# A change to a kernel

A Trainium2 kernel in raw Bass. Each change is traced through the code before it is run; then its result is given, and at the end why.

## The inputs

The reference program's inputs, by name, type and shape:

~~~text
L0_attn_x: float32 [16, 256, 128]
L0_attn_w_qkv: float32 [128, 384]
L0_attn_w_out: float32 [128, 128]
L0_attn_b_out: float32 [128]
L0_attn_proj: float32 [16, 8, 32]
L0_ffn_router_w: float32 [8, 128]
L0_ffn_router_b: float32 [8]
L0_ffn_temperature: float32 [1]
L0_ffn_wg: float32 [8, 128, 256]
L0_ffn_wp: float32 [8, 128, 256]
L0_ffn_wo: float32 [8, 256, 128]
~~~

## The kernel

This version passes the check below. Parts that the changes do not touch are left out, as marked.

~~~python
from contextlib import ExitStack
import concourse.bass as bass
from concourse import mybir
F32 = mybir.dt.float32
F32R = mybir.dt.float32r
I32 = mybir.dt.int32
ALU = mybir.AluOpType
ACT = mybir.ActivationFunctionType
AX_X = mybir.AxisListType.X
P = 128
LN_EPS = 1e-5
DEN_EPS = 1e-6
GATE_EPS = 1e-8
SINKHORN_ITERS = 3
SQRT_TABLE = "sqrt_and_others"
EXP_LN_TABLE = "natural_log_exp_and_others"
def build_program(nc, x, wqT, wkT, wv, w_out, b_out, proj, router_wT, router_b, temperature, w_expert, out):
    D = wv.shape[0]
    NT = x.shape[1] // D
    NB = NT // 2
    HEADS, F = 16, proj.shape[1]
    HD = D // HEADS
    E = router_wT.shape[1]
    FF = w_expert.shape[2] // 3
    FC = FF // P
    FEAT = HEADS * F
    CH = FEAT // P
    HC = HEADS // CH
    VC = HC * HD
    AUG = VC + HC
    TOPK = 2
    ST = 256
    SLOT_TILES = (NT * P * TOPK - E) // ST + E
    LOOP = 6
    GROUP = 4
    NG = NT // GROUP
    RING = 8
    BY_ACT = 2
    LOOP_FROM = 2
    LINKS = 8
    LAST_LINKS = 3
    EARLY = 8
    slots_x = nc.dram_tensor("slots_x", [SLOT_TILES * ST, D], F32, kind="Internal").ap()
    slots_y = nc.dram_tensor("slots_y", [SLOT_TILES * ST, D], F32, kind="Internal").ap()
    with ExitStack() as ctx:
        def sb(name, shape, dt=F32):
            return ctx.enter_context(nc.sbuf_tensor(name, shape, dt))
        def sem(name):
            return ctx.enter_context(nc.semaphore(name))
# ... lines 50 to 59 left out
        acc = sb("acc", [P, NT, D])
# ... lines 61 to 88 left out
        W = NT * E
# ... lines 90 to 100 left out
        weight = [sb(f"weight{k}", [P, NT]) for k in range(TOPK)]
# ... lines 102 to 119 left out
        y_back = sb("y_back", [P, RING, TOPK, D])
        bank = [ctx.enter_context(nc.psum_tensor(f"bank{i}", [P, 512], F32)) for i in range(8)]
        V_BANK, Z_BANK, QT_BANK, KV_BANK, ROUTE_BANK = 0, 1, 5, 6, 7
        ND = CH * AUG
        x_landed = [sem(f"x_landed{g}") for g in range(NG)]
        feature_weights_landed, weights_landed, zeros_landed = (
            sem(n) for n in ("feature_weights_landed", "weights_landed", "zeros_landed"))
        zeros_set, consts_set, ident_set, chunk_mask_set = (
            sem(n) for n in ("zeros_set", "consts_set", "ident_set", "chunk_mask_set"))
        stats_done, moments_done, std_done, rstd_done, shift_done = (
            sem(n) for n in ("stats_done", "moments_done", "std_done", "rstd_done", "shift_done"))
        xn_by_dve, xn_by_act = sem("xn_by_dve"), sem("xn_by_act")
        xnT_ready, xnT_copied, scores_ready, base_added = (
            sem(n) for n in ("xnT_ready", "xnT_copied", "scores_ready", "base_added"))
        diag_ready, w_feat_ready, w_feat_copied = sem("diag_ready"), sem("w_feat_ready"), sem("w_feat_copied")
        xT_staged = [sem(f"xT_staged{i}") for i in range(2)]
        z_ready, z_negmax, z_shifted, feat_ready = (
            sem(n) for n in ("z_ready", "z_negmax", "z_shifted", "feat_ready"))
        v_ready, v_copied, kv_ready, kv_masked = (sem(n) for n in ("v_ready", "v_copied", "kv_ready", "kv_masked"))
        qT_ready, qT_copied, nd_ready, den_step, att_ready = (
            sem(n) for n in ("qT_ready", "qT_copied", "nd_ready", "den_step", "att_ready"))
        attT_ready, attT_copied, proj_ready, acc_added = (
            sem(n) for n in ("attT_ready", "attT_copied", "proj_ready", "acc_added"))
        route_step = sem("route_step")
        row_shifted, row_exped, row_summed, row_lned, row_normed = (
            sem(n) for n in ("row_shifted", "row_exped", "row_summed", "row_lned", "row_normed"))
        cols_in, col_maxed, col_summed, col_lned, col_normed, rows_in = (
            sem(n) for n in ("cols_in", "col_maxed", "col_summed", "col_lned", "col_normed", "rows_in"))
        gates_exped, mask_ready, counts_ready, slots_ready, experts_ready = (
            sem(n) for n in ("gates_exped", "mask_ready", "counts_ready", "slots_ready", "experts_ready"))
        scattered = sem("scattered")
        w_landed = [sem(f"w_landed{i}") for i in range(LOOP)]
        rows_landed = [sem(f"rows_landed{i}") for i in range(2)]
        y_stored = [sem(f"y_stored{i}") for i in range(2)]
        w_high_ready, w_low_ready, xT_high_ready, xT_low_ready = (
            sem(n) for n in ("w_high_ready", "w_low_ready", "xT_high_ready", "xT_low_ready"))
        xT_ready, up_ready, relu_done, hidden_ready, y_ready, y_copied = (
            sem(n) for n in ("xT_ready", "up_ready", "relu_done", "hidden_ready", "y_ready", "y_copied"))
        gathered = [sem(f"gathered{i}") for i in range(RING)]
        row_added = [sem(f"row{k}_added") for k in range(TOPK)]
        out_stored = sem("out_stored")
        N_FEATURE_WEIGHTS, N_WEIGHTS = 4, 5
        def routing_tile(j):
            return (j % 2) * NB + j // 2
        def by_tile(t):
            return t[:, :].rearrange("p (i e) -> p i e", e=E)
        def wide(t, n):
            return t[:, :].unsqueeze(2).broadcast_to([P, t.shape[1], n])
        def over_tiles(t, n):
            return t[:, :].unsqueeze(1).broadcast_to([P, n, t.shape[1]])
        def qT_bank(h, route):
            return QT_BANK if h == 0 or route else ROUTE_BANK
        def late(v, n):
            return not isinstance(v, int) or v >= n
        def attend_early(engine, step):
            step(-1, -1, 1, back=False, tail=False, route=True)
            step(0, 0, 0, tail=False, route=True)
            for b in range(1, LOOP_FROM):
                step(b, b // 2, b % 2)
            with engine.Fori(LOOP_FROM // 2, EARLY // 2) as i:
                step(2 * i, i, 0)
                step(2 * i + 1, i, 1)
        def attend_late(step):
            for b in range(EARLY, NB + 1):
                step(b, b // 2, b % 2, front=b + 1 < NB, back=b < NB)
        def ahead(n, q, r):
            return LOOP * q + r + n, q + (r + n) // LOOP, (r + n) % LOOP
        def before(q, r):
            return LOOP // 2 * q + r // 2
        def exists(k):
            return not isinstance(k, int) or k < SLOT_TILES
        def experts(engine, step):
            for k in range(LOOP):
                step(k // LOOP, k % LOOP)
            last = (SLOT_TILES - LOOP + 1) // LOOP
            with engine.Fori(1, last) as q:
                for r in range(LOOP):
                    step(q, r)
            for k in range(LOOP * last, SLOT_TILES):
                step(k // LOOP, k % LOOP)
        block = ctx.enter_context(nc.Block())
        @block.sync
        def _(sp):
            for g in range(NG):
                cols = slice(g * GROUP * D, (g + 1) * GROUP * D)
                sp.dma_start(acc[:, g * GROUP:(g + 1) * GROUP, :].rearrange("p j d -> p (j d)"),
                             x[:, cols]).then_inc(x_landed[g], 16)
            for dst, src in ((wv_sb[:, :], wv), (w_out_sb[:, :], w_out), (b_out_sb[:, :], b_out.broadcast_to([P, D])),
                             (router_b_sb[:, :], router_b.broadcast_to([P, E])),
                             (temp_sb[:, :], temperature.broadcast_to([P, 1]))):
                sp.dma_start(dst, src).then_inc(weights_landed, 16)
            sp.wait_ge(zeros_set, 1)
            ZR = ST * SLOT_TILES // P
            for r in range(0, ZR, 2):
                rows = slots_x.rearrange("(p r) d -> p (r d)", p=P)
                sp.dma_start(rows[:, r * D:(r + 2) * D], zeros[:, :]).then_inc(zeros_landed, 16)
            def stage(f_half, par):
                f = 2 * f_half + par
                sp.wait_ge(z_ready, 4 * (f - 1))
                sp.wait_ge(v_ready, f - 1)
                cols = bass.ds(f * (2 * P), 2 * P)
                sp.dma_start(xT_stage[par][:, :], xnT[:, cols]).then_inc(xT_staged[par], 16)
            sp.wait_ge(xnT_copied, NG)
            with sp.Fori(LOOP_FROM // 2, EARLY // 2) as i:
                stage(i, 1)
                stage(i + 1, 0)
            expert_reg = sp.alloc_register("expert_reg")
            ys = slots_y.rearrange("(k t p) d -> k p t d", t=2, p=P)
            xs = slots_x.rearrange("(k t p) d -> k p t d", t=2, p=P)
            def load_rows(k, q, r):
                if late(k, 2):
                    sp.wait_ge(xT_ready, k - 1)
                sp.dma_start(x_tile[r % 2][:, :, :],
                             xs[bass.ds(k, 1), :, :, :].rearrange("a p t d -> (a p) t d"))\
                    .then_inc(rows_landed[r % 2], 16)
            def load_weights(k, q, r):
                sp.reg_load(expert_reg, expert_i[0:1, bass.ds(k, 1)])
                e = bass.ds(sp.snap(expert_reg, min_val=0, max_val=E - 1), 1)
                if late(k, LOOP):
                    sp.wait_ge(y_ready, k - LOOP + 1)
                sp.dma_start(w_tile[r][:, :], w_expert[e, :, :].rearrange("a p n -> (a p) n"))\
                    .then_inc(w_landed[r], 16)
            def store_tile(k, q, r):
                sp.wait_ge(y_copied, k + 1)
                sp.dma_start(ys[bass.ds(k, 1), :, :, :].rearrange("a p t d -> (a p) t d"),
                             y_tile[r % 2][:, :, :]).then_inc(y_stored[r % 2], 16)
            def expert_step(q, r):
                weights, rows = ahead(LOOP - 1, q, r), ahead(4, q, r)
                if exists(weights[0]) and late(weights[0], LOOP):
                    load_weights(*weights)
                if exists(rows[0]):
                    load_rows(*rows)
                store_tile(*ahead(0, q, r))
            sp.wait_ge(experts_ready, 1)
            for k in range(LOOP):
                load_weights(*ahead(k, 0, 0))
            sp.wait_ge(scattered, 16 * NT * TOPK)
            for k in range(4):
                load_rows(*ahead(k, 0, 0))
            experts(sp, expert_step)
            for g in range(NG):
                sp.wait_ge(row_added[TOPK - 1], GROUP * (g + 1))
                sp.wait_ge(acc_added, GROUP // 2 * (g + 1))
                cols = slice(g * GROUP * D, (g + 1) * GROUP * D)
                sp.dma_start(out[:, cols], acc[:, g * GROUP:(g + 1) * GROUP, :].rearrange("p j d -> p (j d)"))\
                    .then_inc(out_stored, 16)
            sp.wait_ge(out_stored, 16 * NG)
        @block.gpsimd
        def _(pool):
            pool.memset(zeros[:, :], 0.0).then_inc(zeros_set, 1)
            pool.memset(ident[:, :], 0.0).then_inc(zeros_set, 1)
            pool.memset(eps_tile[:, :], LN_EPS).then_inc(consts_set, 1)
            pool.memset(ones[:, :], 1.0).then_inc(consts_set, 1)
            pool.memset(head_of_row[:, :], 1.0).then_inc(zeros_set, 1)
            pool.memset(earlier[:, :], 1.0).then_inc(zeros_set, 1)
            pool.memset(scan_keep[:, :, :], 1.0).then_inc(zeros_set, 1)
            for i in range(2):
                pool.memset(v_aug[i][:, :, :, VC:AUG], 1.0).then_inc(consts_set, 1)
            pool.wait_ge(zeros_set, 5)
            pool.affine_select(out=ident[:, :], in_=ident[:, :], compare_op=ALU.not_equal, fill=1.0, base=0,
                               pattern=[[-1, P]], channel_multiplier=1).then_inc(ident_set, 1)
            pool.affine_select(out=head_of_row[:, :], in_=head_of_row[:, :], compare_op=ALU.is_ge, fill=0.0, base=0,
                               pattern=[[-HD, HEADS]], channel_multiplier=1).then_inc(zeros_set, 1)
            pool.affine_select(out=earlier[:, :], in_=earlier[:, :], compare_op=ALU.is_ge, fill=0.0, base=-1,
                               pattern=[[1, P]], channel_multiplier=-1).then_inc(consts_set, 1)
            pool.wait_ge(zeros_set, 6)
            pool.affine_select(out=head_of_row[:, :], in_=head_of_row[:, :], compare_op=ALU.is_ge, fill=0.0,
                               base=HD - 1, pattern=[[HD, HEADS]], channel_multiplier=-1).then_inc(ident_set, 1)
            pool.memset(scan_keep[:, :, 0:1], 0.0).then_inc(consts_set, 1)
            pool.iota(rank_of_expert[:, :], pattern=[[-1, E]], base=E, channel_multiplier=0,
                      allow_small_or_imprecise_dtypes=True).then_inc(consts_set, 1)
            pool.iota(tile_number[:, :, :], pattern=[[1, SLOT_TILES], [0, E]], base=0, channel_multiplier=0,
                      allow_small_or_imprecise_dtypes=True).then_inc(consts_set, 1)
            pool.wait_ge(weights_landed, 16 * N_WEIGHTS)
            for g in range(NG):
                tiles = acc[:, g * GROUP:(g + 1) * GROUP, :]
                pool.wait_ge(xn_by_dve, g + 1)
                pool.wait_ge(xn_by_act, g + 1)
                pool.tensor_tensor(tiles, tiles, xn[:, g * GROUP:(g + 1) * GROUP, :], ALU.add)\
                    .then_inc(base_added, 1)
                pool.wait_ge(base_added, 2 * g + 1)
                pool.tensor_tensor(tiles, tiles, over_tiles(b_out_sb, GROUP), ALU.add).then_inc(base_added, 1)
            pool.wait_ge(zeros_landed, 16 * (ST * SLOT_TILES // P // 2))
            for k in range(TOPK):
                pool.wait_ge(slots_ready, k + 1)
                for j in range(NT):
                    i = routing_tile(j)
                    pool.indirect_dma_start(slots_x, bass.IndirectOffsetOnAxis(slot_i[k][:, i:i + 1], 0),
                                            xn[:, j, :], None).then_inc(scattered, 16)
            def weights_low(k, q, r):
                pool.wait_ge(w_high_ready, k + 1)
                pool.tensor_tensor(w_low[r % 2][:, :], w_tile[r][:, 0:2 * FF], w_high[r % 2][:, :].bitcast(F32),
                                   ALU.subtract).then_inc(w_low_ready, 1)
            experts(pool, lambda q, r: weights_low(*ahead(0, q, r)))
            pool.wait_ge(y_stored[0], 16 * ((SLOT_TILES + 1) // 2))
            pool.wait_ge(y_stored[1], 16 * (SLOT_TILES // 2))
            for j in range(NT):
                i = routing_tile(j)
                if j >= RING:
                    pool.wait_ge(row_added[1], j - RING + 1)
                for k in range(TOPK):
                    pool.indirect_dma_start(y_back[:, j % RING, k, :], None, slots_y,
                                            bass.IndirectOffsetOnAxis(slot_i[k][:, i:i + 1], 0))\
                        .then_inc(gathered[j % RING], 16)
            for r in range(RING):
                pool.wait_ge(gathered[r], 16 * TOPK * (NT // RING))
        CONSTS = 8
        @block.tensor
        def _(pe):
            def feature_weights():
                pe.wait_ge(diag_ready, 1)
                diag = proj_diag[:, :, :].rearrange("p h f -> p (h f)")
                pe.matmul(bank[2][:, :], wkT_sb[:, :], diag, start=True, stop=True).then_inc(w_feat_ready, 1)
                pe.matmul(bank[3][:, :], wqT_sb[:, :], diag, start=True, stop=True).then_inc(w_feat_ready, 1)
            def keep_warm(n, free_bank):
                for _ in range(n):
                    pe.matmul(bank[free_bank][:, 0:P], ones[:, :], ones[:, :], start=True, stop=True)
            def transposes(g):
                if g >= 2:
                    pe.wait_ge(xnT_copied, g - 1)
                pe.wait_ge(xn_by_dve, g + 1)
                pe.wait_ge(xn_by_act, g + 1)
                for t in range(GROUP):
                    mm = pe.transpose(bank[g % 2][:, t * P:(t + 1) * P], xn[:, g * GROUP + t, :], ident[:, :])
                mm.then_inc(xnT_ready, 1)
            def router(g):
                pe.wait_ge(xnT_copied, g + 1)
                for t in range(GROUP):
                    j = g * GROUP + t
                    i = routing_tile(j)
                    mm = pe.matmul(bank[ROUTE_BANK][:, i * E:(i + 1) * E], xnT[:, j * P:(j + 1) * P],
                                   router_sb[:, :], start=True, stop=True)
                mm.then_inc(scores_ready, 1)
            pe.wait_ge(consts_set, CONSTS)
# ... lines 354 to 363 left out
            def xT(f, par, half):
                if isinstance(f, int):
                    return xnT[:, (2 * f + half) * P:(2 * f + half + 1) * P]
                return xT_stage[par][:, half * P:(half + 1) * P]
            def z(n, f, f_half, par):
                if n == 0 and not isinstance(f, int):
                    pe.wait_ge(xT_staged[par], 16 * (f_half + par - LOOP_FROM // 2))
                if late(f, 1):
                    pe.wait_ge(z_shifted, 4 * f + n - 3)
                pe.matmul(bank[Z_BANK + n][:, :], xT(f, par, n % 2), w_feat[:, n // 2, :],
                          start=True, stop=True).then_inc(z_ready, 1)
            def v(f, par):
                if late(f, 1):
                    pe.wait_ge(v_copied, f)
                for h in range(2):
                    mm = pe.matmul(bank[V_BANK][:, h * P:(h + 1) * P], xT(f, par, h),
                                   wv_sb[:, :], start=True, stop=True)
                mm.then_inc(v_ready, 1)
            def kv(b, par):
                pe.wait_ge(feat_ready, 4 * b + 2)
                pe.wait_ge(v_copied, b + 1)
                if late(b, 1):
                    pe.wait_ge(att_ready, b)
                if isinstance(b, int) and b == EARLY:
                    pe.wait_ge(y_copied, SLOT_TILES)
                for c in range(CH):
                    for h in range(2):
                        mm = pe.matmul(bank[KV_BANK][:, c * AUG:(c + 1) * AUG], feat[par][h][:, c * P:(c + 1) * P],
                                       v_aug[par][:, h, c, :], start=(h == 0), stop=(h == 1))
                mm.then_inc(kv_ready, 1)
            def qT(h, b, par, route):
# ... lines 395 to 397 left out
                elif h == 1:
                    pe.wait_ge(slots_ready, TOPK)
                    pe.wait_ge(qT_copied, 2 * b)
                elif late(b, 2):
# ... lines 402 to 406 left out
            def numden(b, par):
                pe.wait_ge(qT_copied, 2 * b + 2)
                pe.wait_ge(kv_masked, b + 1)
                for h in range(2):
                    for c in range(CH):
                        at = ND + (h * CH + c) * AUG
                        mm = pe.matmul(bank[KV_BANK][:, at:at + AUG], qT_sb[h][:, c * P:(c + 1) * P],
                                       kv_sb[par][:, c, :], start=True, stop=True)
                mm.then_inc(nd_ready, 1)
            def attention_T(b):
                pe.wait_ge(att_ready, b + 1)
                for h in range(2):
                    mm = pe.transpose(bank[V_BANK][:, (2 + h) * P:(3 + h) * P], att[:, h * P:(h + 1) * P],
                                      ident[:, :])
                mm.then_inc(attT_ready, 1)
            def project(b, last, route):
                pe.wait_ge(attT_copied, b + 1)
                if not last:
                    pe.wait_ge(qT_copied, 2 * b + (4 if route else 3))
                for h in range(2):
                    mm = pe.matmul(bank[QT_BANK][:, h * P:(h + 1) * P], attT[:, h * P:(h + 1) * P],
                                   w_out_sb[:, :], start=True, stop=True)
                mm.then_inc(proj_ready, 1)
            def route_link(n):
                part = n % 5
                if n < 0:
                    router(NG - 1)
                elif n >= 5 * SINKHORN_ITERS:
                    if n == 5 * SINKHORN_ITERS + 1:
                        pe.wait_ge(mask_ready, 1)
                        pe.matmul(bank[ROUTE_BANK][:, 0:W], earlier[:, :], mask[:, :], start=True, stop=True)
                        pe.matmul(bank[ROUTE_BANK][:, W:2 * W], ones[:, :], mask[:, :], start=True, stop=True)\
                            .then_inc(counts_ready, 1)
                elif part == 2:
                    pe.wait_ge(row_normed, n // 5 + 1)
                    for h in range(2):
                        mm = pe.transpose(bank[ROUTE_BANK][:, h * P:(h + 1) * P], row_log[:, h * P:(h + 1) * P],
                                          ident[:, :])
                    mm.then_inc(cols_in, 1)
                elif part == 4:
                    pe.wait_ge(col_normed, n // 5 + 1)
                    for h in range(2):
                        mm = pe.transpose(bank[ROUTE_BANK][:, W + h * P:W + (h + 1) * P],
                                          col_log[:, h * P:(h + 1) * P], ident[:, :])
                    mm.then_inc(rows_in, 1)
            def step(b, b_half, par, front=True, back=True, tail=True, route=False):
                f, f_half, f_par = b + 1, b_half + par, 1 - par
                link = LINKS * f if route else None
                if front:
                    z(0, f, f_half, f_par)
                elif back:
                    keep_warm(6, ROUTE_BANK)
                if route:
                    route_link(link - 1)
                if front:
                    z(1, f, f_half, f_par)
                if route:
                    for n in range(3):
                        route_link(link + n)
                    z(2, f, f_half, f_par)
                    route_link(link + 3)
                    route_link(link + 4)
                    z(3, f, f_half, f_par)
                    route_link(link + 5)
                    route_link(link + 6)
                if front:
                    v(f, f_par)
                if back:
                    kv(b, par)
                if tail:
                    attention_T(b - 1)
                if not front and back:
                    keep_warm(3, ROUTE_BANK)
                if back:
                    qT(0, b, par, route)
                if front and not route:
                    z(2, f, f_half, f_par)
                if back:
                    qT(1, b, par, route)
                if route and back:
                    route_link(link + LINKS)
                if front and not route:
                    z(3, f, f_half, f_par)
                if tail:
                    project(b - 1, last=not back, route=route)
                if not front and back:
                    keep_warm(3, Z_BANK)
                if back:
                    numden(b, par)
            pe.wait_ge(xnT_copied, NG)
            pe.wait_ge(w_feat_copied, 2)
            attend_early(pe, step)
            def rows_T(k, q, r):
                pe.wait_ge(rows_landed[r % 2], 16 * (before(q, r) + 1))
                if late(k, 2):
                    pe.wait_ge(xT_low_ready, k - 1)
                for t in range(2):
                    mm = pe.transpose(bank[r % 2][:, t * P:(t + 1) * P], x_tile[r % 2][:, t, :], ident[:, :])
                mm.then_inc(xT_ready, 1)
# ... lines 506 to 519 left out
            def down(k, q, r):
                pe.wait_ge(hidden_ready, k + 1)
                if late(k, 2):
                    pe.wait_ge(y_copied, k - 1)
                for t in range(2):
                    for c in range(FC):
                        at = 2 * FF + c * D
                        mm = pe.matmul(bank[6 + r % 2][:, t * D:(t + 1) * D], hidden[r % 2][:, c, t * P:(t + 1) * P],
                                       w_tile[r][:, at:at + D], start=(c == 0), stop=(c == FC - 1))
                mm.then_inc(y_ready, 1)
            def expert_step(q, r):
                if exists(ahead(2, q, r)[0]):
                    rows_T(*ahead(2, q, r))
                if exists(ahead(1, q, r)[0]):
                    up(*ahead(1, q, r))
                down(*ahead(0, q, r))
            pe.wait_ge(v_copied, EARLY + 1)
            pe.wait_ge(z_shifted, 4 * (EARLY + 1))
            pe.wait_ge(acc_added, EARLY - 1)
            pe.wait_ge(att_ready, EARLY)
            rows_T(0, 0, 0)
            rows_T(1, 0, 1)
# ... lines 542 to 545 left out
        def _(act):
# ... lines 547 to 551 left out
            def root(g):
                act.wait_ge(moments_done, g + 1)
                tiles = slice(g * GROUP, (g + 1) * GROUP)
                act.activation(std[:, tiles], moments[:, tiles, 1], ACT.Sqrt, bias=eps_tile[:, :])\
                    .then_inc(std_done, 1)
            def normalise(g):
                act.wait_ge(shift_done, g + 1)
                for j in range((g + 1) * GROUP - BY_ACT, (g + 1) * GROUP):
                    ins = act.activation(xn[:, j, :], acc[:, j, :], ACT.Identity, bias=shift[:, j:j + 1],
                                         scale=rstd[:, j:j + 1])
                ins.then_inc(xn_by_act, 1)
            def copy_xnT(g):
                act.wait_ge(xnT_ready, g + 1)
                act.copy(xnT[:, g * GROUP * P:(g + 1) * GROUP * P], bank[g % 2][:, :]).then_inc(xnT_copied, 1)
            for g in range(NG + 2):
                if g < NG:
                    root(g)
                if 1 <= g <= NG:
                    normalise(g - 1)
                if g >= 2:
                    copy_xnT(g - 2)
                if g == 3:
                    for n in range(2):
                        act.wait_ge(w_feat_ready, n + 1)
                        act.copy(w_feat[:, n, :], bank[2 + n][:, :]).then_inc(w_feat_copied, 1)
            act.preload_act_table_set(EXP_LN_TABLE)
            def features(n, f, par):
                act.wait_ge(z_shifted, 4 * f + n + 1)
                if late(f, 2):
                    if n < 2:
                        act.wait_ge(kv_ready, f - 1)
                    else:
                        act.wait_ge(qT_ready, 2 * f - 4 + n - 1)
                act.activation(feat[par][n][:, :], z_sb[n][:, :], ACT.Exp).then_inc(feat_ready, 1)
            def copy_v(f, par):
                act.wait_ge(v_ready, f + 1)
                if late(f, 2):
                    act.wait_ge(kv_ready, f - 1)
                act.copy(v_aug[par][:, :, :, 0:VC], bank[V_BANK][:, 0:2 * P]
                         .rearrange("p (h c v) -> p h c v", h=2, c=CH)).then_inc(v_copied, 1)
            def copy_qT(h, b, route):
                act.wait_ge(qT_ready, 2 * b + h + 1)
                if late(b, 1):
                    act.wait_ge(nd_ready, b)
                act.copy(qT_sb[h][:, :], bank[qT_bank(h, route)][:, :]).then_inc(qT_copied, 1)
            def copy_attT(b):
                act.wait_ge(attT_ready, b + 1)
                if late(b, 1):
                    act.wait_ge(proj_ready, b)
                act.copy(attT[:, :], bank[V_BANK][:, 2 * P:4 * P]).then_inc(attT_copied, 1)
            def route_link(n):
                it, part = n // 5, n % 5
                if n == 5 * SINKHORN_ITERS:
                    act.wait_ge(rows_in, SINKHORN_ITERS)
                    act.activation(gate_exp[:, :], bank[ROUTE_BANK][:, W:2 * W], ACT.Exp).then_inc(gates_exped, 1)
                elif n < 5 * SINKHORN_ITERS:
                    if part == 0:
                        act.wait_ge(row_shifted, it + 1)
                        act.activation(row_exp[:, :], row_shift[:, :], ACT.Exp).then_inc(row_exped, 1)
                    elif part == 1:
                        act.wait_ge(row_summed, it + 1)
                        act.activation(row_ln[:, :], row_sum[:, :], ACT.Ln).then_inc(row_lned, 1)
                    elif part == 3:
                        act.wait_ge(col_maxed, it + 1)
                        act.activation(col_exp[:, :], bank[ROUTE_BANK][:, 0:W], ACT.Exp, bias=col_negmax[:, :],
                                       accum_out=col_sum[:, :]).then_inc(col_summed, 1)
                        act.wait_ge(col_summed, it + 1)
                        act.activation(col_ln[:, :], col_sum[:, :], ACT.Ln).then_inc(col_lned, 1)
            def step(b, b_half, par, front=True, back=True, tail=True, route=False):
                f, f_par = b + 1, 1 - par
                link = LINKS * f if route else None
                def links(*slots):
                    for n in slots:
                        if route:
                            route_link(link + n)
                links(0)
                if front:
                    features(0, f, f_par)
                links(1, 2)
                if front:
                    features(1, f, f_par)
                links(3, 4)
                if route:
                    features(2, f, f_par)
                    links(5, 6, 7)
                if back:
                    copy_qT(0, b, route)
                if tail:
                    copy_attT(b - 1)
                if route:
                    copy_v(f, f_par)
                if back:
                    copy_qT(1, b, route)
                if front and not route:
                    copy_v(f, f_par)
                    features(2, f, f_par)
                if front:
                    features(3, f, f_par)
            attend_early(act, step)
            def rows_high(k, q, r):
                act.wait_ge(xT_ready, k + 1)
                if late(k, 2):
                    act.wait_ge(up_ready, 2 * k - 2)
                act.copy(xT_high[r % 2][:, :], bank[r % 2][:, 0:ST]).then_inc(xT_high_ready, 1)
            def weights_high(k, q, r):
                act.wait_ge(w_landed[r], 16 * (q + 1))
                act.copy(w_high[r % 2][:, :], w_tile[r][:, 0:2 * FF]).then_inc(w_high_ready, 1)
            def relu(k, q, r):
                act.wait_ge(up_ready, 2 * k + 1)
                if late(k, 2):
                    act.wait_ge(hidden_ready, k - 1)
                act.activation(gate_act[r % 2][:, :], bank[2 + r % 2][:, :], ACT.Relu).then_inc(relu_done, 1)
            def expert_step(q, r):
                if exists(ahead(2, q, r)[0]):
                    rows_high(*ahead(2, q, r))
                    weights_high(*ahead(2, q, r))
                if exists(ahead(1, q, r)[0]):
                    relu(*ahead(1, q, r))
            for k in range(2):
                weights_high(k, 0, k)
            for k in range(2):
                rows_high(k, 0, k)
            relu(0, 0, 0)
            experts(act, expert_step)
            attend_late(step)
        @block.vector
        def _(dve):
            dve.memset(chunk_mask[:, :], 0.0).then_inc(chunk_mask_set, 1)
            dve.wait_ge(chunk_mask_set, 1)
            for m in range(HC):
                rows = slice(F * m, F * (m + 1))
                dve.memset(chunk_mask[rows, HD * m:HD * (m + 1)], 1.0).then_inc(chunk_mask_set, 1)
                dve.memset(chunk_mask[rows, VC + m:VC + m + 1], 1.0).then_inc(chunk_mask_set, 1)
            def statistics(g):
                dve.wait_ge(x_landed[g], 16)
                for t in range(GROUP):
                    ins = dve.bn_stats(stats[:, g * GROUP + t, :], acc[:, g * GROUP + t, :])
                ins.then_inc(stats_done, 1)
                dve.wait_ge(stats_done, g + 1)
                for t in range(GROUP):
                    ins = dve.bn_aggr(moments[:, g * GROUP + t, :], stats[:, g * GROUP + t, :])
                ins.then_inc(moments_done, 1)
            def normalise(g):
                tiles = slice(g * GROUP, (g + 1) * GROUP)
                dve.wait_ge(std_done, g + 1)
                dve.reciprocal(rstd[:, tiles], std[:, tiles]).then_inc(rstd_done, 1)
                dve.wait_ge(rstd_done, g + 1)
                dve.scalar_tensor_tensor(shift[:, tiles], moments[:, tiles, 0], -1.0, rstd[:, tiles],
                                         ALU.mult, ALU.mult).then_inc(shift_done, 1)
                for t in range(GROUP - BY_ACT):
                    j = g * GROUP + t
                    ins = dve.tensor_scalar(xn[:, j, :], acc[:, j, :], moments[:, j, 0:1], rstd[:, j:j + 1],
                                            ALU.subtract, ALU.mult)
                ins.then_inc(xn_by_dve, 1)
            for g in range(NG + 1):
                if g < NG:
                    statistics(g)
                if g >= 1:
# ... lines 710 to 715 left out
            def args(n):
                return bank[Z_BANK + n][:, :].rearrange("p (h f) -> p h f", f=F)
            def z_max(n, f):
                dve.wait_ge(z_ready, 4 * f + n + 1)
                dve.tensor_reduce(neg_max[n][:, :], args(n), AX_X, ALU.max, negate=True).then_inc(z_negmax, 1)
            def z_shift(n, f):
                dve.wait_ge(z_negmax, 4 * f + n + 1)
                if late(f, 1):
                    dve.wait_ge(feat_ready, 4 * f + n - 3)
                dve.tensor_tensor(z_sb[n][:, :].rearrange("p (h f) -> p h f", f=F), args(n), wide(neg_max[n], F),
                                  ALU.add).then_inc(z_shifted, 1)
            def mask_kv(b, par):
                dve.wait_ge(kv_ready, b + 1)
                if late(b, 2):
                    dve.wait_ge(nd_ready, b - 1)
                dve.tensor_tensor(kv_sb[par][:, :, :], bank[KV_BANK][:, 0:CH * AUG].rearrange("p (c a) -> p c a", c=CH),
                                  over_tiles(chunk_mask, CH), ALU.mult).then_inc(kv_masked, 1)
            nd = bank[KV_BANK][:, ND:ND + 2 * CH * AUG].rearrange("p (c a) -> p c a", a=AUG)
            def denominators(b):
                dve.wait_ge(nd_ready, b + 1)
                dve.tensor_scalar(den[:, :, :], nd[:, :, VC:AUG], DEN_EPS, None, ALU.add).then_inc(den_step, 1)
            def invert(b):
                dve.wait_ge(den_step, 2 * b + 1)
                dve.reciprocal(inv_den[:, :, :], den[:, :, :]).then_inc(den_step, 1)
            def divide(b):
                dve.wait_ge(den_step, 2 * b + 2)
                if late(b, 1):
                    dve.wait_ge(attT_ready, b)
                dve.tensor_tensor(att[:, :].rearrange("p (c m d) -> p c m d", c=2 * CH, m=HC),
                                  nd[:, :, 0:VC].rearrange("p c (m d) -> p c m d", m=HC),
                                  inv_den[:, :, :].unsqueeze(3).broadcast_to([P, 2 * CH, HC, HD]), ALU.mult)\
                    .then_inc(att_ready, 1)
            def add_projection(b):
                dve.wait_ge(proj_ready, b + 1)
                if not late(b, 1):
                    dve.wait_ge(base_added, 2 * NG)
                tiles = acc[:, bass.ds(2 * b, 2), :]
                dve.tensor_tensor(tiles, bank[QT_BANK][:, 0:2 * P].rearrange("p (t d) -> p t d", t=2), tiles, ALU.add)\
                    .then_inc(acc_added, 1)
            def combine(g, k):
                if k == 0:
                    dve.wait_ge(acc_added, min((g + 1) * GROUP // 2, EARLY + g))
                for j in range(g * GROUP, (g + 1) * GROUP):
                    if k == 0:
                        dve.wait_ge(gathered[j % RING], 16 * TOPK * (j // RING + 1))
                    else:
                        dve.wait_ge(row_added[0], j + 1)
                    i = routing_tile(j)
                    dve.scalar_tensor_tensor(acc[:, j, :], y_back[:, j % RING, k, :], weight[k][:, i:i + 1],
                                             acc[:, j, :], ALU.mult, ALU.add).then_inc(row_added[k], 1)
            own = [0]
            def settle(ins):
                own[0] += 1
                ins.then_inc(route_step, 1)
                dve.wait_ge(route_step, own[0])
            def choose(k, values):
                settle(dve.tensor_reduce(top[k][:, :], by_tile(values), AX_X, ALU.max))
                settle(dve.tensor_tensor(by_tile(is_best), by_tile(values), wide(top[k], E), ALU.is_equal))
                settle(dve.tensor_tensor(by_tile(ranked), by_tile(is_best), over_tiles(rank_of_expert, NT), ALU.mult))
                settle(dve.tensor_reduce(best_rank[:, :], by_tile(ranked), AX_X, ALU.max))
                settle(dve.tensor_tensor(by_tile(chosen[k]), by_tile(ranked), wide(best_rank, E), ALU.is_equal))
            def route_link(n):
                it, part = n // 5, n % 5
                if n < 5 * SINKHORN_ITERS:
                    if part == 0:
                        if it == 0:
                            dve.wait_ge(scores_ready, NG)
                            settle(dve.tensor_tensor(
                                by_tile(scores), bank[ROUTE_BANK][:, 0:W].rearrange("p (i e) -> p i e", e=E),
                                over_tiles(router_b_sb, NT), ALU.add))
                            settle(dve.tensor_scalar(scores[:, :], scores[:, :], inv_temp[:, :], None, ALU.mult))
                            src = scores[:, :]
                        else:
                            dve.wait_ge(rows_in, it)
                            src = bank[ROUTE_BANK][:, W:2 * W]
                        src = src.rearrange("p (i e) -> p i e", e=E)
                        settle(dve.tensor_reduce(row_max[:, :], src, AX_X, ALU.max))
                        dve.tensor_tensor(by_tile(row_shift), src, wide(row_max, E), ALU.subtract)\
                            .then_inc(row_shifted, 1)
                    elif part == 1:
                        dve.wait_ge(row_exped, it + 1)
                        dve.tensor_reduce(row_sum[:, :], by_tile(row_exp), AX_X, ALU.add).then_inc(row_summed, 1)
                    elif part == 2:
                        dve.wait_ge(row_lned, it + 1)
                        dve.tensor_tensor(by_tile(row_log), by_tile(row_shift), wide(row_ln, E), ALU.subtract)\
                            .then_inc(row_normed, 1)
                    elif part == 3:
                        dve.wait_ge(cols_in, it + 1)
                        dve.tensor_reduce(col_negmax[:, :], bank[ROUTE_BANK][:, 0:W], AX_X, ALU.max, negate=True)\
                            .then_inc(col_maxed, 1)
                    elif part == 4:
                        dve.wait_ge(col_lned, it + 1)
                        dve.tensor_scalar(col_log[:, :], bank[ROUTE_BANK][:, 0:W], col_negmax[:, :], col_ln[:, :],
                                          ALU.add, ALU.subtract).then_inc(col_normed, 1)
                elif n == 5 * SINKHORN_ITERS:
                    dve.wait_ge(gates_exped, 1)
                    settle(dve.tensor_reduce(gate_sum[:, :], by_tile(gate_exp), AX_X, ALU.add))
                    settle(dve.tensor_scalar(gate_sum[:, :], gate_sum[:, :], GATE_EPS, None, ALU.add))
                    settle(dve.reciprocal(gate_inv[:, :], gate_sum[:, :]))
                    settle(dve.tensor_tensor(by_tile(gates), by_tile(gate_exp), wide(gate_inv, E), ALU.mult))
                    choose(0, gates)
                elif n == 5 * SINKHORN_ITERS + 1:
                    settle(dve.scalar_tensor_tensor(rest[:, :], chosen[0][:, :], -4.0, gates[:, :], ALU.mult, ALU.add))
                    choose(1, rest)
                    dve.tensor_tensor(mask[:, :], chosen[0][:, :], chosen[1][:, :], ALU.add).then_inc(mask_ready, 1)
                elif n == 5 * SINKHORN_ITERS + 2:
                    place()
                elif n == 5 * SINKHORN_ITERS + 3:
                    settle(dve.tensor_tensor(top_sum[:, :], top[0][:, :], top[1][:, :], ALU.add))
                    settle(dve.tensor_scalar(top_sum[:, :], top_sum[:, :], GATE_EPS, None, ALU.add))
                    settle(dve.reciprocal(top_inv[:, :], top_sum[:, :]))
                    for k in range(TOPK):
                        settle(dve.tensor_tensor(weight[k][:, :], top[k][:, :], top_inv[:, :], ALU.mult))
            def place():
# ... lines 830 to 851 left out
                settle(dve.tensor_reduce(expert_f[:, :], past[:, :, :], AX_X, ALU.add))
                dve.tensor_scalar(expert_i[:, :], expert_f[:, :], float(E - 1), None, ALU.min).then_inc(experts_ready, 1)
            def step(b, b_half, par, front=True, back=True, tail=True, route=False, group=None):
                f = b + 1
                link = LINKS * f if route else None
                divides = tail and not (isinstance(b, int) and b == EARLY)
                if divides:
                    denominators(b - 1)
                    invert(b - 1)
                    divide(b - 1)
                if front:
                    z_max(0, f)
                if route:
                    route_link(link)
                if front and not route:
                    z_max(1, f)
                if front:
                    z_shift(0, f)
                if route:
                    route_link(link + 1)
                    z_max(1, f)
                    route_link(link + 2)
                if front:
                    z_shift(1, f)
                if route:
                    route_link(link + 3)
                if back and not route:
                    mask_kv(b, par)
                if group is not None:
                    combine(group, 0)
                if front:
                    z_max(2, f)
                if group is not None:
                    combine(group, 1)
                if route:
                    route_link(link + 4)
                if front:
                    z_shift(2, f)
                if route:
                    route_link(link + 5)
                if front:
                    z_max(3, f)
                if route:
                    route_link(link + 6)
                    z_shift(3, f)
                    route_link(link + 7)
                if back and route:
                    mask_kv(b, par)
                    for n in range(LAST_LINKS):
                        route_link(link + LINKS + n)
                if tail:
                    if group is not None:
                        dve.wait_ge(row_added[TOPK - 1], (group + 1) * GROUP)
                    add_projection(b - 1)
                if front and not route:
                    z_shift(3, f)
            dve.wait_ge(chunk_mask_set, 1 + 2 * HC)
            dve.wait_ge(consts_set, CONSTS)
            dve.wait_ge(weights_landed, 16 * N_WEIGHTS)
            settle(dve.tensor_scalar(temp_lim[:, :], temp_sb[:, :], 0.1, None, ALU.max))
            settle(dve.reciprocal(inv_temp[:, :], temp_lim[:, :]))
            attend_early(dve, step)
            denominators(EARLY - 1)
            invert(EARLY - 1)
            divide(EARLY - 1)
            def rows_low(k, q, r):
                dve.wait_ge(xT_high_ready, k + 1)
                dve.tensor_tensor(xT_low[r % 2][:, :], bank[r % 2][:, 0:ST], xT_high[r % 2][:, :].bitcast(F32),
                                  ALU.subtract).then_inc(xT_low_ready, 1)
            def multiply(k, q, r):
                dve.wait_ge(relu_done, k + 1)
                dve.wait_ge(up_ready, 2 * k + 2)
                if late(k, 2):
                    dve.wait_ge(y_ready, k - 1)
                dve.tensor_tensor(hidden[r % 2][:, :, :].rearrange("p c s -> p (c s)"), bank[4 + r % 2][:, :],
                                  gate_act[r % 2][:, :], ALU.mult).then_inc(hidden_ready, 1)
            def copy_y(k, q, r):
                dve.wait_ge(y_ready, k + 1)
                if late(k, 2):
                    dve.wait_ge(y_stored[r % 2], 16 * before(q, r))
                dve.tensor_copy(y_tile[r % 2][:, :, :].rearrange("p t d -> p (t d)"), bank[6 + r % 2][:, 0:2 * D])\
                    .then_inc(y_copied, 1)
            def expert_step(q, r):
                if exists(ahead(2, q, r)[0]):
                    rows_low(*ahead(2, q, r))
                if exists(ahead(1, q, r)[0]):
                    multiply(*ahead(1, q, r))
                copy_y(*ahead(0, q, r))
            rows_low(0, 0, 0)
            rows_low(1, 0, 1)
            multiply(0, 0, 0)
            experts(dve, expert_step)
            def late_step(b, b_half, par, front, back):
                group = b - EARLY - 1 if EARLY < b <= EARLY + NG else None
                step(b, b_half, par, front=front, back=back, group=group)
            attend_late(late_step)
            for g in range(NB - EARLY, NG):
                combine(g, 0)
                combine(g, 1)
def kernel(L0_attn_x, L0_attn_w_qkv, L0_attn_w_out, L0_attn_b_out, L0_attn_proj, L0_ffn_router_w, L0_ffn_router_b,
           L0_ffn_temperature, L0_ffn_wg, L0_ffn_wp, L0_ffn_wo):
    import numpy as np
    import concourse.bacc as bacc
    from concourse.bass_utils import run_bass_kernel_spmd
    x = np.asarray(L0_attn_x)
    B, T, D = x.shape
    NT = B * T // P
    w_qkv = np.asarray(L0_attn_w_qkv)
    wg, wp, wo = (np.asarray(a) for a in (L0_ffn_wg, L0_ffn_wp, L0_ffn_wo))
    E, _, FF = wg.shape
# ... lines 962 to 975 left out
    arrays = {n: np.ascontiguousarray(a) for n, a in arrays.items()}
    nc = bacc.Bacc("TRN2", target_bir_lowering=False, num_devices=1)
    args = [nc.dram_tensor(n, a.shape, mybir.dt.from_np(a.dtype), kind="ExternalInput").ap() for n, a in arrays.items()]
    out = nc.dram_tensor("out_dram", (P, NT * D), F32, kind="ExternalOutput").ap()
# ... lines 980 to 984 left out
~~~

## The check

Each version is built for the chip and then run in the instruction-level simulator with its race detector on. The run must end, and the outputs must be finite and agree with the reference within bounds. A version can fail by a data race, a semaphore race, a deadlock, NaN or inf, wrong values, a read of memory that it has not written, or a refusal by the build. The simulator fills memory that was never written with NaN and refuses most reads of bytes that still belong to an earlier tile.

## Change 1, to the kernel above

~~~diff
--- before.py
+++ after.py
@@ -157,7 +157,7 @@
             sem(n) for n in ("xT_ready", "up_ready", "relu_done", "hidden_ready", "y_ready", "y_copied"))
         gathered = [sem(f"gathered{i}") for i in range(RING)]
         row_added = [sem(f"row{k}_added") for k in range(TOPK)]
-        out_stored = sem("out_stored")
+        rows_weighed, out_stored = sem("rows_weighed"), sem("out_stored")
         N_FEATURE_WEIGHTS, N_WEIGHTS = 4, 5
         def routing_tile(j):
             return (j % 2) * NB + j // 2
@@ -169,6 +169,10 @@
             return t[:, :].unsqueeze(1).broadcast_to([P, n, t.shape[1]])
         def qT_bank(h, route):
             return QT_BANK if h == 0 or route else ROUTE_BANK
+        def ring_slots(g):
+            return slice(g * GROUP % RING, g * GROUP % RING + GROUP)
+        def late_group(b):
+            return b - EARLY - 1 if EARLY < b <= EARLY + NG else None
         def late(v, n):
             return not isinstance(v, int) or v >= n
         def attend_early(engine, step):
@@ -258,7 +262,7 @@
                 load_rows(*ahead(k, 0, 0))
             experts(sp, expert_step)
             for g in range(NG):
-                sp.wait_ge(row_added[TOPK - 1], GROUP * (g + 1))
+                sp.wait_ge(row_added[TOPK - 1], g + 1)
                 sp.wait_ge(acc_added, GROUP // 2 * (g + 1))
                 cols = slice(g * GROUP * D, (g + 1) * GROUP * D)
                 sp.dma_start(out[:, cols], acc[:, g * GROUP:(g + 1) * GROUP, :].rearrange("p j d -> p (j d)"))\
@@ -316,7 +320,7 @@
             for j in range(NT):
                 i = routing_tile(j)
                 if j >= RING:
-                    pool.wait_ge(row_added[1], j - RING + 1)
+                    pool.wait_ge(row_added[1], (j - RING) // GROUP + 1)
                 for k in range(TOPK):
                     pool.indirect_dma_start(y_back[:, j % RING, k, :], None, slots_y,
                                             bass.IndirectOffsetOnAxis(slot_i[k][:, i:i + 1], 0))\
@@ -583,6 +587,13 @@
                     else:
                         act.wait_ge(qT_ready, 2 * f - 4 + n - 1)
                 act.activation(feat[par][n][:, :], z_sb[n][:, :], ACT.Exp).then_inc(feat_ready, 1)
+            def weigh(g, k):
+                for j in range(g * GROUP, (g + 1) * GROUP):
+                    if k == 0:
+                        act.wait_ge(gathered[j % RING], 16 * TOPK * (j // RING + 1))
+                    i = routing_tile(j)
+                    ins = act.mul(y_back[:, j % RING, k, :], y_back[:, j % RING, k, :], weight[k][:, i:i + 1])
+                ins.then_inc(rows_weighed, 1)
             def copy_v(f, par):
                 act.wait_ge(v_ready, f + 1)
                 if late(f, 2):
@@ -617,7 +628,7 @@
                                        accum_out=col_sum[:, :]).then_inc(col_summed, 1)
                         act.wait_ge(col_summed, it + 1)
                         act.activation(col_ln[:, :], col_sum[:, :], ACT.Ln).then_inc(col_lned, 1)
-            def step(b, b_half, par, front=True, back=True, tail=True, route=False):
+            def step(b, b_half, par, front=True, back=True, tail=True, route=False, group=None):
                 f, f_par = b + 1, 1 - par
                 link = LINKS * f if route else None
                 def links(*slots):
@@ -642,9 +653,13 @@
                     copy_v(f, f_par)
                 if back:
                     copy_qT(1, b, route)
+                if group is not None:
+                    weigh(group, 0)
                 if front and not route:
                     copy_v(f, f_par)
                     features(2, f, f_par)
+                if group is not None:
+                    weigh(group, 1)
                 if front:
                     features(3, f, f_par)
             attend_early(act, step)
@@ -673,7 +688,9 @@
                 rows_high(k, 0, k)
             relu(0, 0, 0)
             experts(act, expert_step)
-            attend_late(step)
+            def late_step(b, b_half, par, front, back):
+                step(b, b_half, par, front=front, back=back, group=late_group(b))
+            attend_late(late_step)
         @block.vector
         def _(dve):
             dve.memset(chunk_mask[:, :], 0.0).then_inc(chunk_mask_set, 1)
@@ -755,14 +772,11 @@
             def combine(g, k):
                 if k == 0:
                     dve.wait_ge(acc_added, min((g + 1) * GROUP // 2, EARLY + g))
-                for j in range(g * GROUP, (g + 1) * GROUP):
-                    if k == 0:
-                        dve.wait_ge(gathered[j % RING], 16 * TOPK * (j // RING + 1))
-                    else:
-                        dve.wait_ge(row_added[0], j + 1)
-                    i = routing_tile(j)
-                    dve.scalar_tensor_tensor(acc[:, j, :], y_back[:, j % RING, k, :], weight[k][:, i:i + 1],
-                                             acc[:, j, :], ALU.mult, ALU.add).then_inc(row_added[k], 1)
+                else:
+                    dve.wait_ge(row_added[0], g + 1)
+                dve.wait_ge(rows_weighed, TOPK * g + k + 1)
+                tiles = acc[:, g * GROUP:(g + 1) * GROUP, :]
+                dve.tensor_tensor(tiles, y_back[:, ring_slots(g), k, :], tiles, ALU.add).then_inc(row_added[k], 1)
             own = [0]
             def settle(ins):
                 own[0] += 1
@@ -901,7 +915,7 @@
                         route_link(link + LINKS + n)
                 if tail:
                     if group is not None:
-                        dve.wait_ge(row_added[TOPK - 1], (group + 1) * GROUP)
+                        dve.wait_ge(row_added[TOPK - 1], group + 1)
                     add_projection(b - 1)
                 if front and not route:
                     z_shift(3, f)
@@ -942,8 +956,7 @@
             multiply(0, 0, 0)
             experts(dve, expert_step)
             def late_step(b, b_half, par, front, back):
-                group = b - EARLY - 1 if EARLY < b <= EARLY + NG else None
-                step(b, b_half, par, front=front, back=back, group=group)
+                step(b, b_half, par, front=front, back=back, group=late_group(b))
             attend_late(late_step)
             for g in range(NB - EARLY, NG):
                 combine(g, 0)
~~~

### Trace

**Step 1. Hunks, in order.**
- Semaphores: `rows_weighed` is added beside `out_stored`.
- Helpers: `ring_slots(g)` and `late_group(b)`.
- sync: the output store waits on `row_added[1]` at `g + 1` instead of `GROUP * (g + 1)`.
- gpsimd: reuse of a `y_back` slot waits on `row_added[1]` at `(j - RING) // GROUP + 1`.
- scalar: new `weigh(g, k)`, in-place `act.mul` on `y_back`, scaled by a column of `weight[k]`, with one `rows_weighed` increment per call.
- scalar `step`: gains `group`; `weigh(group, 0)` follows `copy_qT(1, b, route)`, and `weigh(group, 1)` follows `features(2, f, f_par)`.
- scalar: `late_step` replaces the direct `attend_late(step)`.
- vector `combine`: one `tensor_tensor` over four tiles, waiting on `rows_weighed`; the gathered waits move to ACT.
- vector `step` and `late_step`: wait count `group + 1`, and the shared `late_group`.

**Step 2. Sizes.** `row_log` is transposed as two blocks of P columns, and `cols_in` data fills `bank[ROUTE_BANK][:, 0:W]`, while `W:2 * W` sits in a 512-column bank. So W = NT*E = 256. The step for b = 7 in `attend_early` fronts f = 8, and `pe.wait_ge(v_copied, EARLY + 1)` needs it, so NB > 8 and NT > 16. NT divides 256, hence NT is at least 32, NB at least 16 and NG at least 8. The numbers below use NT = 32, NB = 16, NG = 8; the larger case only adds trips.

**Step 3. Does every group get a `weigh`?** `late_group(b)` gives 0 at b = 9, 3 at b = 12, and 7 at b = 16. Both engines use it. The trailing vector loop `for g in range(NB - EARLY, NG)` is `range(8, 8)`, which is empty; at NT = 64 it is `range(24, 16)`, empty too. No group lacks its ACT half.

**Step 4. Ring slots and reuse counts.** `ring_slots(0)` is 0:4, `ring_slots(1)` is 4:8, `ring_slots(2)` is 0:4, `ring_slots(7)` is 4:8, matching `j % RING`. For gpsimd, j = 8 waits for `row_added[1]` at 1, meaning group 0's second combine; j = 12 waits for 2; j = 31 waits for (23)//4 + 1 = 6, group 5, the former owner of slots 4:8. That combine waits for the ACT writes through `rows_weighed`, so reuse is ordered after both writers and readers. The sync store at g waits for g + 1 and finds group g complete.

**Step 5. Is the new scalar operand legal and written?** `act.mul` reads SBUF and takes a `[P, 1]` scale; the Trainium skill on ScalarE lists per-partition pointer scales and multiplication. `y_back` is filled by the gathers: `gathered[j % RING]` at `16 * TOPK * (j // RING + 1)` is 32 for j = 0, so both k have landed, and 64 for j = 8. `weight[k]` is made by vector routing link 18, through `settle`, during step 0; later ACT waits on `z_shifted` stand behind it. For k = 1 there is no gathered wait, but the k = 0 call came earlier on the same ACT queue and waited for both DMAs. These operands close.

**Step 6. Can one increment cover four multiplications?** `ins.then_inc(rows_weighed, 1)` sits on the last. The Trainium skill's page on PSUM calls ScalarE's queue strict FIFO, and engine-attached increments fire on completion. The four muls touch disjoint slots. Values: `weigh(0, 0)` gives 1, `weigh(0, 1)` gives 2, `weigh(3, 0)` gives 7, `weigh(7, 1)` gives 16. `combine` waits for `TOPK * g + k + 1`: the same 1, 2, 7, 16. Counts agree.

**Step 7. Can ACT reach `weigh(g, 0)` while vector waits in `combine(g, 0)`?** Take b = 9, f = 10, g = 0. Front is true since 10 < 16, and route is false. Vector has run `z_max` 0 and 1, `z_shift` 0 and 1, and `mask_kv(9)`, so `z_shifted` stands at 42. ACT runs `features(0, 10)`, needing 41, and `features(1, 10)`, needing 42. Then come `copy_qT(0, 9)`, `copy_attT(8)` and `copy_qT(1, 9)`. PE issues kv(9), attention_T(8), qT(0), z(2, 10), qT(1); its z(2, 10) needs `4 * f + n - 3` = 39, already met. Part of `qT` is left out (kernel, lines 395 to 397 and 402 to 406), so its complete wait list is unseen; nothing printed needs a later vector instruction. Gathers of tiles 0 to 7 need no `row_added`. On the printed lines, `weigh(0, 0)` can complete, and `combine(0, 0)` then passes.

**Step 8. Can ACT reach `weigh(g, 1)` while vector waits in `combine(g, 1)`?** After `combine(0, 0)`, vector's step in order is:
- `z_max(2, f)`
- `combine(group, 1)`
- `z_shift(2, f)`

`combine(0, 1)` now holds `dve.wait_ge(rows_weighed, TOPK * g + k + 1)`, that is 2. The second increment comes only from `weigh(0, 1)`. ACT's order after `weigh(0, 0)` is:
- `copy_v(f, f_par)`
- `features(2, f, f_par)`
- `weigh(group, 1)`

`features(2, 10)` begins with `act.wait_ge(z_shifted, 4 * f + n + 1)`, which is 43. `z_shifted` stands at 42. The 43rd increment is issued by `z_shift(2, 10)`, on the vector queue behind `combine(0, 1)`.

**Step 9. Is there any other source that breaks the circle?** `z_shifted` is incremented only by `z_shift`, one per call; f = 0 to 9 gave 40, then n = 0 and 1 gave 42. `rows_weighed` is incremented only by `weigh`, and stands at 1. Both queues are in order, so neither ACT nor vector can pass its wait. Vector waits for ACT's `weigh(0, 1)`, ACT waits for vector's `z_shift(2, 10)`. Before the change `combine(g, 1)` waited only on `row_added[0]`, vector's own count, so the same position was harmless. The cycle holds on every schedule.

**Step 10. Remaining places before that point.** `combine(0, 0)` reads and writes `acc` tiles 0 to 3 after `acc_added` reaches min(2, 8) = 2, which covers projections 0 and 1; `add_projection` also waited for all `base_added`. `combine(0, 1)` would wait for `row_added[0]` at 1, which orders its update of the same tiles. The `tensor_tensor` operands are both `[P, 4, D]` in SBUF from partition 0. No earlier race or refusal shows.

**Step 11. Forecast.** Operands, ring reuse and counts hold. The first fault met is the wait cycle at b = 9 between `combine(0, 1)` on vector and `features(2, 10)` on ACT. It is certain, and it arises before the first group is finished, so no output is stored. The run should stop in a deadlock.

Verdict before the run: it deadlocks (chance of passing: 2 in 100).

### Result

The version deadlocked.

~~~text
DeadlockException: Deadlock detected!
simulate(): machine quiescent with 41 timeline(s) still parked — deadlock:
  core 0 I-2180: parked on SemWait { wait: SyncWait { sync_type: semaphore, id: 143, ant_name: Some("att_ready"), wait_mode: sem_ge_imm, wait_value: Some(10), wait_reg: None }, receive_overhead_ns: 29 }
  core 0 I-3024: parked on SemWait { wait: SyncWait { sync_type: semaphore, id: 133, ant_name: Some("z_shifted"), wait_mode: sem_ge_imm, wait_value: Some(43), wait_reg: None }, receive_overhead_ns: 4 }
  core 0 I-4028: parked on SemWait { wait: SyncWait { sync_type: semaphore, id: 196, ant_name: Some("rows_weighed"), wait_mode: sem_ge_imm, wait_value: Some(2), wait_reg: None }, receive_overhead_ns: 7 }
[cut]
~~~

## Trying a fix

Step 8 found it: `z_shifted` at 43 is ACT's `features(2, 10)`, and `rows_weighed` at 2 is vector's `combine(0, 1)`. `att_ready` at 10 likely follows; the list is cut. Issuing `weigh(group, 1)` before `features` breaks the circle and leaves vector's order alone.

~~~diff
--- before.py
+++ after.py
@@ -656,9 +656,8 @@
                 if group is not None:
                     weigh(group, 0)
+                    weigh(group, 1)
                 if front and not route:
                     copy_v(f, f_par)
                     features(2, f, f_par)
-                if group is not None:
-                    weigh(group, 1)
                 if front:
                     features(3, f, f_par)
~~~

Both `rows_weighed` increments of a group now precede `features(2, f)`, and the second call needs only gathers already awaited, so `combine(group, 1)` passes and `z_shift(2, f)` follows. Counts stay 1 to 16, and the last two steps have no front work. The deadlock hid everything later: slot reuse, the in-place multiplications under the race detector and the unprinted waits of `qT`. The printed orders cover the first two, so a pass is likely. Chance of passing: 88 in 100.

The patched version passed the check.

The run confirms that the cycle is gone, and the check found no second fault behind it; it was not made on a chip. The patch cures: both multiplications stay on ACT and no wait is loosened. It gives up the placing of `copy_v` and `features(2, f, f_par)` between the two `weigh` calls, so both now queue behind all eight multiplications. Moving `combine(group, 1)` behind `z_shift(2, f)` would also break the cycle; that was not tried.

## Why change 1 failed

A wait may not stand in an in-order queue ahead of an instruction that must complete, directly or through other engines, before the increment it waits for can be made. The rule follows from the code's waits plus queue order: the Trainium skill's page on PSUM calls the ScalarE and VectorE queues strict FIFO. Before the change `combine(g, 1)` waited only for `row_added[0]`, vector's own semaphore, so its place ahead of `z_shift(2, f)` was safe. A chip would hang too (not run).

The trace in hindsight. Steps 8 and 9 decided it, and they hold. Step 7 rested in part on left-out lines of `qT`. The first result settles that doubt for b = 9: ACT was parked in `features(2, f, f_par)`, so it had already passed `copy_qT` and `weigh(group, 0)`. The pass settles it for the later steps. The operands, ring reuse and counts of steps 4 to 6 stand unchanged in the patched version, which passed.

To carry over. When part of a loop body moves to another in-order engine, write both engines' issue orders for one step side by side and check that no new wait comes before an instruction that its producer's queue needs, directly or through other engines, before it can make the increment.
